# A change to a kernel

A Trainium2 kernel in raw Bass. Each change is traced through the code before it is run; then its result is given, and at the end why.

## The inputs

From the reference program:

~~~python
kernel_name = 'mk_xattn_ffn_d2_seqx_r8_0e7dd9'
~~~

The reference program's inputs, by name, type and shape:

~~~text
x: float32 [4, 256, 256]
ctx_1024: float32 [4, 256, 128]
L0_xattn_in_proj_w: float32 [256, 128]
L0_xattn_conv_w: float32 [256, 1, 4]
L0_xattn_conv_b: float32 [256]
L0_xattn_x_proj_w: float32 [40, 256]
L0_xattn_dt_proj_w: float32 [256, 8]
L0_xattn_dt_proj_b: float32 [256]
L0_xattn_A_log: float32 [256, 16]
L0_xattn_D: float32 [256]
L0_ffn_W_up: float32 [16, 448, 256]
L0_ffn_W_gate: float32 [16, 448, 256]
L0_ffn_W_down: float32 [16, 256, 448]
L0_ffn_gate_inp: float32 [16, 256]
L1_xattn_in_proj_w: float32 [256, 128]
L1_xattn_conv_w: float32 [256, 4]
L1_xattn_conv_b: float32 [256]
L1_xattn_x_proj_w: float32 [40, 256]
L1_xattn_dt_proj_w: float32 [256, 8]
L1_xattn_dt_proj_b: float32 [256]
L1_xattn_A_log: float32 [256, 16]
L1_xattn_D: float32 [256]
L1_ffn_w_gate: float32 [256, 64]
L1_ffn_w_shared_up: float32 [256, 128]
L1_ffn_w_shared_down: float32 [64, 256]
L1_ffn_w_up: float32 [64, 256, 64]
L1_ffn_w_down: float32 [64, 32, 256]
~~~

## The kernel

This version passes the check below. Parts that the changes do not touch are left out, as marked.

~~~python
from contextlib import ExitStack
import concourse.bass as bass
from concourse import mybir
ALU = mybir.AluOpType
ACT = mybir.ActivationFunctionType
F32 = mybir.dt.float32
F32R = mybir.dt.float32r
BF16 = mybir.dt.bfloat16
AX_X = mybir.AxisListType.X
P = 128
BANK = 512
class Stage:
    def __init__(self, sem):
        self.sem, self.n = sem, 0
    def mark(self, ins, by=1):
        ins.then_inc(self.sem, by)
        self.n += by
        return self.n
def build(nc, x, ctxT, in_projT, ssm_par, x_projT, dt_projT, gate0T, up0T, down0T,
          gate1T, sh_upT, sh_down, grp1, ident_in, sel3_in, tri_in, sel64_in, steps_in, out):
    NL = 2
    B, L = 4, 256
    TOK = B * L
    TT = TOK // P
    C = x.shape[1]
    KC = C // P
    DI = in_projT.shape[2]
    ND = DI // P
    NS = 16
    DR = dt_projT.shape[1]
    HALF = TOK // 2
# ... lines 32 to 43 left out
    NB = (TOPK0 * TOK + E0 * (P - 1)) // P
# ... lines 45 to 48 left out
    with ExitStack() as ctx:
# ... lines 50 to 58 left out
        xs = sb("xs", [P, TT, C])
        ctx_sb = sb("ctx_sb", [P, TOK])
        inp = sb("inp", [P, NL, DI])
        par = sb("par", [P, NL, ND, 8])
        hpar = sb("hpar", [P, NL, ND, 8])
        alog = sb("alog", [P, NL, ND, NS])
# ... lines 65 to 70 left out
        delta = sb("delta", [P, ND, TOK])
        bc3 = sb("bc3", [P, TOK], BF16)
        negA = sb("negA", [P, NL, ND, NS])
        diagD = sb("diagD", [P, ND, P])
        dtlo = sb("dtlo", [DR, TOK])
        t0 = sb("t0", [P, ND, TOK])
        t1 = sb("t1", [P, ND, TOK])
        dA = sb("dA", [P, RING, ND, HALF])
        dBu = sb("dBu", [P, RING, ND, HALF])
        hs = sb("hs", [P, RING, ND, HALF])
        hC = sb("hC", [P, RING, ND, HALF])
        xn_rows = hs[:, :, :, :].rearrange("p r d t -> p (r d t)").rearrange("p (j c) -> p j c", c=C)
        Csb = sb("Csb", [P, RING, HALF])
        Bsb = sb("Bsb", [P, RING, HALF])
        stats = sb("stats", [P, TT, 6])
        mv = sb("mv", [P, TT, 2])
        rstd = sb("rstd", [P, TT])
        expo = sb("expo", [P, TT])
        xnT = sb("xnT", [P, KC, TOK])
        gate_th = xnT
# ... lines 91 to 120 left out
        zero = ysb[:, 0, :]
        gb = [t.rearrange("p (j c) -> p j c", c=C) for t in
              (dA[:, :, :, :].rearrange("p r d t -> p (r d t)"), big, hC[:, :, :, :].rearrange("p r d t -> p (r d t)"),
               delta[:, :, :].rearrange("p d t -> p (d t)"))]
        xd = nc.dram_tensor("xd", ((NB + 1 + RING) * P, C), F32, kind="Internal").ap()
        yd = nc.dram_tensor("yd", (NB * P, C), F32, kind="Internal").ap()
        bcd = nc.dram_tensor("bcd", (2, STEPS + RING, HALF), F32, kind="Internal").ap()
        GR = 4
        GN = grp1.shape[2]
        with (nc.sbuf_tensor("ug0", [P, WR, KC, 2 * H0], F32) as ug0, nc.sbuf_tensor("dn0", [HP, WR, HK, C], F32) as dn0,
              nc.sbuf_tensor("u", [P, ND, TOK], F32) as u, nc.sbuf_tensor("du", [P, ND, TOK], F32) as du,
              nc.sbuf_tensor("y1", [P, ND, TOK], F32) as y1):
            xb = y1[:, 0, :]
            z0 = y1
        g1w = sb("g1w", [P, GR, GN])
        w_hi, w_lo = sb("w_hi", [P, RING, GN], F32R), sb("w_lo", [P, RING, GN], F32R)
        x_hi, x_lo = sb("x_hi", [P, KC, TOK], F32R), sb("x_lo", [P, KC, TOK], F32R)
        selr, w_of = sb("selr", [P, RING, P], F32R), sb("w_of", [P, TOK], F32R)
        h_hi, h_lo = sb("h_hi", [P, RING, BANK], F32R), sb("h_lo", [P, RING, BANK], F32R)
        s_par, s_ctx = sem("s_par"), sem("s_ctx")
        s_in = [sem(f"s_in{i}") for i in range(6)]
# ... lines 142 to 150 left out
        pe_s, act_s, dve_s, pool_s = Stage(sem("pe_s")), Stage(sem("act_s")), Stage(sem("dve_s")), Stage(sem("pool_s"))
# ... lines 152 to 154 left out
        hc_done, y_done = sem("hc_done"), sem("y_done")
        s_bcd = sem("s_bcd")
        s_b, s_c = ([sem(f"s_{n}{q}") for q in range(RING)] for n in "bc")
        w_loaded = sem("w_loaded")
        x_turned, xdT_ready = sem("x_turned"), sem("xdT_ready")
        up_done, th_done, p_done, h_done = sem("up_done"), sem("th_done"), sem("p_done"), sem("h_done")
        h_turned, hT_ready, dn_done, y_evac = sem("h_turned"), sem("hT_ready"), sem("dn_done"), sem("y_evac")
        da1, dbu1, scan1, hc1, add1 = (sem(n) for n in ("da1", "dbu1", "scan1", "hc1", "add1"))
        s_comb = sem("s_comb")
        g_g, g_v, g_w, g_th, g_p, g_q, g_h, g_dn, g_hhi, g_hlo, g_whi, g_wlo = (sem(f"g_{n}") for n in
            ("g", "v", "w", "th", "p", "q", "h", "dn", "hhi", "hlo", "whi", "wlo"))
        block = ctx.enter_context(nc.Block())
        x_t = x.rearrange("(j p) c -> p j c", p=P)
        out_t = out.rearrange("(j p) c -> p j c", p=P)
        def places(*names):
            return {n: i + 1 for i, n in enumerate(" ".join(names).split())}
# ... lines 171 to 185 stand in the diff
            return i * BODY + c
        def per(i, c, ring):
            return i * (BODY // ring) + c // ring
        BODIES = 2 * NS // BSTEP
        SLOTS = (NB - LEAD + BODY - 1) // BODY * BODY + LEAD
        def bodies(eng, body):
            for h in range(2):
                first = h * BODIES // 2
                with eng.Fori(first, first + BODIES // 2) as i:
                    body(i, h, (i - first) * BSTEP)
            with eng.Fori(BODIES, (SLOTS - LEAD) // BODY) as i:
                body(i, None, None)
        @block.sync
        def _(sp):
            sp.dma_start(ctx_sb[:, 0:HALF], ctxT[:, 0:HALF]).then_inc(s_in[0], 16)
# ... lines 201 to 212 stand in the diff
            sp.dma_start(gate1[:, :, :], gate1T).then_inc(s_in[4], 16)
            sp.dma_start(shu[:, :, :], sh_upT).then_inc(s_in[4], 16)
            sp.dma_start(shd[:, :], sh_down).then_inc(s_in[4], 16)
            sp.dma_start(steps[:, :], steps_in).then_inc(s_in[5], 16)
            sp.wait_ge(dve_s.sem, DVE["zero"])
            sp.dma_start(xd.rearrange("(b p) c -> p b c", p=P), zero[:, :].unsqueeze(1).to_broadcast([P, NB + 1 + RING, C])).then_inc(s_zero, 16)
            def load_expert(e, q):
                sp.dma_start(ug0[:, q, :, :], up0T[bass.ds(e, 1), :, :, :].rearrange("o p k n -> (o p) k n")).then_inc(s_w[q], 16)
                sp.dma_start(dn0[:, q, :, :], down0T[bass.ds(e, 1), :, :, :].rearrange("o p k n -> (o p) k n")).then_inc(s_w[q], 16)
            for q in range(WR):
                load_expert(q, q)
            sp.dma_start(yd.rearrange("(b p) c -> p b c", p=P), zero[:, :].unsqueeze(1).to_broadcast([P, NB, C])).then_inc(s_zero, 16)
            for q in range(WR):
                sp.wait_ge(s_w[q], 32)
                sp.sem_inc(w_loaded, 1)
            sp.wait_ge(dve_s.sem, DVE["blocks0"])
            for k in range(TOPK0):
                sp.wait_ge(s_scat[k], TT * 16)
                sp.sem_inc(ranks_in, 1)
            def next_expert(i, q):
                e = i * WR + q
                sp.wait_ge(dn_done, sp.value_load(end_i[0:1, bass.ds(e - WR, 1)], min_val=1, max_val=NB + 1))
                load_expert(e, q)
                sp.wait_ge(s_w[q], i * 32 + 32)
                sp.sem_inc(w_loaded, 1)
            with sp.Fori(1, E0 // WR) as i:
# ... lines 239 to 242 left out
            sp.wait_ge(dn_done, NB + 1)
            for q in range(GR):
                sp.dma_start(g1w[:, q, :], grp1[q]).then_inc(s_g1[q], 16)
            with sp.Fori(1, NG // GR) as i:
                for q in range(GR):
                    sp.wait_ge(g_wlo, i * GR + q - GR + 1)
                    sp.dma_start(g1w[:, q, :], grp1[bass.ds(i * GR + q, 1), :, :].rearrange("o p n -> (o p) n")).then_inc(s_g1[q], 16)
            for h in range(2):
                tiles = slice(h * TT // 2, (h + 1) * TT // 2)
                sp.wait_ge(dve_s.sem, DVE[f"out{h}"])
                sp.dma_start(out_t[:, tiles, :], xs[:, tiles, :]).then_inc(s_store, 16)
            sp.wait_ge(s_store, 32)
        @block.tensor
        def _(pe):
            def mark(ins, name):
                assert PE[name] == pe_s.n + 1, name
                pe_s.mark(ins)
            def project_in(k, h):
                for d in range(ND):
                    ins = pe.matmul(ps[:, 2 * d + h, :], inp[:, k, d * P:(d + 1) * P],
                                    ctx_sb[:, h * HALF:(h + 1) * HALF], start=True, stop=True)
                return ins
            def prep0():
                pe.wait_ge(s_in[0], 32)
# ... lines 267 to 269 left out
                pe.wait_ge(s_in[1], 48)
                for h in range(2):
                    pe.wait_ge(dve_s.sem, DVE[f"u0_{h}"])
                    for d in range(ND):
                        ins = pe.matmul(ps[:, 4 + h, :], xpr[:, 0, d, :], u[:, d, h * HALF:(h + 1) * HALF],
                                        start=(d == 0), stop=(d == ND - 1))
                    mark(ins, f"xdbl0_{h}")
                for h in range(2):
                    pe.wait_ge(act_s.sem, AC[f"bc0_{h}"])
                    for d in range(ND):
                        ins = pe.matmul(ps[:, 2 * d + h, :], dtp_w[:, 0, d * P:(d + 1) * P],
                                        dtlo[:, h * HALF:(h + 1) * HALF], start=True, stop=True)
                    mark(ins, f"dtp0_{h}")
            def xdbl1(h):
                pe.wait_ge(act_s.sem, AC["xdbl1_0"] if h else AC["th_u1_1"])
                pe.wait_ge(dve_s.sem, DVE["u1"])
                for d in range(ND):
                    ins = pe.matmul(ps[:, 7, :], xpr[:, 1, d, :], u[:, d, h * HALF:(h + 1) * HALF],
                                    start=(d == 0), stop=(d == ND - 1))
                mark(ins, f"xdbl1_{h}")
            def dtp1(d, h):
                before = ("xdbl1_1", "v1_0_0", "v1_0_1", "v1_1_0")[2 * d + h]
                pe.wait_ge(act_s.sem, AC[before])
                mark(pe.matmul(ps[:, 7, :], dtp_w[:, 1, d * P:(d + 1) * P], xb[0:DR, h * HALF:(h + 1) * HALF],
                               start=True, stop=True), f"dtp1_{d}_{h}")
            def rep(h, n, q, S):
                rhs = bc3[:, h * HALF:(h + 1) * HALF]
# ... lines 297 to 308 left out
            def mixer0():
                pe.wait_ge(dve_s.sem, DVE["consts"])
                pe.wait_ge(dve_s.sem, DVE["max0_1"])
                for h in range(2):
                    for d in range(ND):
                        ins = pe.matmul(ps[:, 2 * h + d, :], diagD[:, d, :],
                                        u[:, d, h * HALF:(h + 1) * HALF], start=True, stop=True)
                    mark(ins, f"y_init{h}")
                pe.wait_ge(dve_s.sem, DVE["bc0_1"])
# ... lines 318 to 331 left out
            def transpose_in(k):
                for h in range(2):
                    pe.wait_ge(dve_s.sem, DVE[f"yz{k}_{h}"])
                    for j in range(h * TT // 2, (h + 1) * TT // 2):
                        for d in range(ND):
                            ins = pe.transpose(ps[:, 4 + j // 2, (j % 2) * C + d * P:(j % 2) * C + (d + 1) * P],
                                               t0[:, d, j * P:(j + 1) * P], ident[:, :])
                    mark(ins, f"yT{k}_{h}")
                for h in range(2):
                    pe.wait_ge(dve_s.sem, DVE[f"xn{k}_{h}"])
# ... lines 342 to 347 left out
            def logits(k, gate, E):
                pe.wait_ge(s_in[4], 6 * 16)
                for h in range(2):
                    pe.wait_ge(act_s.sem, AC[f"xnT{k}_{h}"])
# ... lines 352 to 413 left out
            def ffn0():
                prepare = {(1, 1): (xdbl1, 0), (2, 0): (xdbl1, 1), (2, 1): (dtp1, 0, 0), (3, 0): (dtp1, 0, 1),
                           (3, 1): (dtp1, 1, 0), (4, 0): (dtp1, 1, 1)}
                def also(s, at):
                    if (s, at) in prepare:
                        prepare[s, at][0](*prepare[s, at][1:])
                pe.wait_ge(dve_s.sem, DVE["blocks0"])
                pe.wait_ge(act_s.sem, AC["xin1"])
# ... lines 422 to 435 left out
            def shared_up1():
                for h in range(2):
                    for c in range(KC):
                        ins = pe.matmul(ps[:, 6 + h, :], shu[:, c, :], xnT[:, c, h * HALF:(h + 1) * HALF],
                                        start=(c == 0), stop=(c == KC - 1))
                    mark(ins, f"sh_up{h}")
            def shared_down1():
                for h in range(2):
                    pe.wait_ge(dve_s.sem, DVE[f"sh_h{h}"])
# ... lines 445 to 449 left out
            def parts(dst, a_hi, a_lo, b_hi, b_lo, where, start):
                for m, (at_a, at_b) in enumerate(where):
                    for p, (a, b) in enumerate(((a_hi, b_hi), (a_hi, b_lo), (a_lo, b_hi))):
# ... lines 453 to 455 left out
            def up1(q, h, n):
                if n is not None:
                    pe.wait_ge(g_p, n)
                for part, done in ((0, g_g), (1, g_v)):
                    if part == 1 and n is not None:
                        pe.wait_ge(g_q, n)
                    ins = parts(ps[:, 4 + part, :], w_hi, w_lo, x_hi, x_lo,
                                [((slice(None), q % RING, slice((2 * c + part) * P, (2 * c + part + 1) * P)),
                                  (slice(None), c, slice(h * HALF, (h + 1) * HALF))) for c in range(KC)], True)
# ... lines 465 to 467 left out
                pe.matmul(ps[:, 6, :], selr[:, q % RING, :], w_of[:, h * HALF:(h + 1) * HALF],
                          start=True, stop=True).then_inc(g_w, 1)
            def down1(q, h, n):
                pe.wait_ge(g_hlo, n)
                for t in range(4):
                    j = 4 * h + t
                    ins = parts(ps[:, j // 2, (j % 2) * C:(j % 2 + 1) * C], h_hi, h_lo, w_hi, w_lo,
                                [((slice(None), h, slice(t * P, (t + 1) * P)),
                                  (slice(None), q % RING, slice(4 * P, 4 * P + C)))], False)
                ins.then_inc(g_dn, 1)
            def ffn1():
                pe.wait_ge(pool_s.sem, POOL["xlo1_1"])
                pe.wait_ge(dve_s.sem, DVE["wlo1_1"])
# ... lines 481 to 493 left out
            def earlier(k, E):
                pe.wait_ge(dve_s.sem, DVE[f"sel{k}"])
# ... lines 496 to 512 left out
            mark(project_in(1, 1), "xin1")
# ... lines 514 to 519 left out
            pe.wait_ge(dve_s.sem, DVE["route1"])
# ... lines 521 to 523 left out
                                       w2x[:, 4 * h + j, :, :].rearrange("p a e -> p (a e)"), ident[:, :])
                mark(ins, f"wT1_{h}")
            ffn1()
        @block.scalar
        def _(act):
            def mark(ins, name):
                assert AC[name] == act_s.n + 1, name
                act_s.mark(ins)
            def prep0():
                halves = [slice(h * HALF, (h + 1) * HALF) for h in range(2)]
                act.wait_ge(dve_s.sem, DVE["hpar"])
                for h, t in enumerate(halves):
                    act.wait_ge(pe_s.sem, PE[f"xin0_{h}"])
                    for d in range(ND):
                        ins = act.activation(u[:, d, t], ps[:, 2 * d + h, :], ACT.Identity, scale=hpar[:, 0, d, 3:4],
                                             bias=hpar[:, 0, d, 4:5])
                    mark(ins, f"tap0_{h}")
                for h, t in enumerate(halves):
                    act.wait_ge(dve_s.sem, DVE[f"conv0_{h}"])
                    mark(act.activation(t0[:, :, t], u[:, :, t], ACT.Tanh), f"th_u0_{h}")
                for h, t in enumerate(halves):
                    act.wait_ge(pe_s.sem, PE[f"xdbl0_{h}"])
                    act.activation(dtlo[:, t], ps[0:DR, 4 + h, :], ACT.Copy)
                    mark(act.activation(bc3[:, t], ps[:, 4 + h, :], ACT.Copy), f"bc0_{h}")
                for h, t in enumerate(halves):
                    act.wait_ge(pe_s.sem, PE[f"dtp0_{h}"])
                    for d in range(ND):
                        ins = act.activation(t1[:, d, t], ps[:, 2 * d + h, :], ACT.Abs, bias=par[:, 0, d, 5:6])
# ... lines 552 to 564 stand in the diff
                            n = j * RING + q
                            S = n + base
                            act.wait_ge(scan_done, S + 1)
                            decay(0, h, n, q).then_inc(da_ready, 1)
                            act.wait_ge(c_ready, S + 1)
                            act.wait_ge(hc_done, S + 1)
                            act.activation(Csb[:, q, :], ps[:, 6 + q, :], ACT.Copy).then_inc(csb_ready, 1)
            def decay(k, h, n, q):
                for d in range(ND):
                    ins = act.activation(
                        dA[:, q, d, :].rearrange("p (b l) -> p b l", b=2)[:, :, 1:L],
                        delta[:, d, h * HALF:(h + 1) * HALF].rearrange("p (b l) -> p b l", b=2)[:, :, 1:L],
                        ACT.Exp, scale=negA[:, k, d, bass.ds(n, 1)])
                return ins
            def take_xn(k):
                for h in range(2):
# ... lines 581 to 590 stand in the diff
            mixer0()
            take_xn(0)
            act.wait_ge(dve_s.sem, DVE["lsub0"])
            mark(act.activation(r0[:, :, :].rearrange("p j e -> p (j e)")[:, 0:TT * E0],
                                r1[:, :, :].rearrange("p j e -> p (j e)")[:, 0:TT * E0], ACT.Exp), "ex0")
            def take_xin1():
                act.wait_ge(pe_s.sem, PE["xin1"])
                mark(act.activation(t0[:, :, :].rearrange("p d (h t) -> p (d h) t", h=2), ps[:, 0:4, :], ACT.Copy), "xin1")
            def tanh_u1(d):
                act.wait_ge(dve_s.sem, DVE[f"conv1_{d}"])
                mark(act.activation(t1[:, d, :], u[:, d, :], ACT.Tanh), f"th_u1_{d}")
            def take_xdbl1(h):
                act.wait_ge(pe_s.sem, PE[f"xdbl1_{h}"])
                mark(act.activation(xb[:, h * HALF:(h + 1) * HALF], ps[:, 7, :], ACT.Copy), f"xdbl1_{h}")
            def take_dtp1(d, h):
                act.wait_ge(pe_s.sem, PE[f"dtp1_{d}_{h}"])
                mark(act.activation(delta[:, d, h * HALF:(h + 1) * HALF], ps[:, 7, :], ACT.Identity,
                                    bias=par[:, 1, d, 5:6]), f"v1_{d}_{h}")
            def exp1(d):
                act.wait_ge(act_s.sem, AC[f"v1_{d}_1"])
                mark(act.activation(t1[:, d, :], delta[:, d, :], ACT.Abs), f"abs1_{d}")
                act.wait_ge(act_s.sem, AC[f"abs1_{d}"])
                mark(act.activation(t0[:, d, :], t1[:, d, :], ACT.Exp, scale=-1.0), f"e1_{d}")
            def ln1():
                act.wait_ge(act_s.sem, AC["e1_1"])
                mark(act.activation(t1[:, :, :], t0[:, :, :], ACT.Ln, bias=1.0), "ln1")
            def y_start1(d):
                act.wait_ge(s_bcd, 4 * 16)
                act.wait_ge(pe_s.sem, PE["dtp1_1_1"])
                mark(act.activation(y1[:, d, :], u[:, d, :], ACT.Copy, scale=par[:, 1, d, 6:7]), f"y1_{d}")
# ... lines 621 to 624 left out
            def gate(i, c):
# ... lines 626 to 630 left out
                act.activation(th[:, c % 2, 0:H0], ps[:, 2 + c % 2, 0:H0], ACT.Tanh, scale=0.5).then_inc(th_done, 1)
# ... lines 632 to 654 left out
            def load_row(row, t, q):
                dst, done = ((Bsb, s_b), (Csb, s_c))[row]
                act.dma_start(dst[:, q, :], bcd[row, bass.ds(t, 1), :].to_broadcast([P, HALF])).then_inc(done[q], 16)
# ... lines 658 to 675 left out
            prepare = {(0, 1): [(tanh_u1, 0)], (1, 0): [(tanh_u1, 1)], (1, 1): [(take_xdbl1, 0)], (2, 0): [(take_xdbl1, 1)],
# ... lines 677 to 679 left out
            def also(s, at):
                for f, *where in prepare.get((s, at), ()):
# ... lines 682 to 686 left out
            act.wait_ge(dve_s.sem, DVE["blocks0"])
# ... lines 688 to 703 left out
            act.wait_ge(dve_s.sem, DVE["delta1"])
# ... lines 705 to 719 left out
            for h in range(2):
                t = slice(h * HALF, (h + 1) * HALF)
                act.wait_ge(dve_s.sem, DVE[f"zh1_{h}"])
                mark(act.activation(t1[:, :, t], t0[:, :, t], ACT.Tanh), f"zth1_{h}")
            take_xn(1)
            for h in range(2):
                t = slice(h * HALF, (h + 1) * HALF)
                act.wait_ge(act_s.sem, AC[f"xnT1_{h}"])
                mark(act.activation(x_hi[:, :, t], xnT[:, :, t], ACT.Copy), f"xhi1_{h}")
            for h in range(2):
                act.wait_ge(pe_s.sem, PE[f"logit1_{h}"])
                mark(act.activation(r0[:, 4 * h:4 * h + 4, :].rearrange("p j e -> p (j e)"), ps[:, 4 + h, 0:4 * E1],
                                    ACT.Exp, scale=-1.0), f"ex1_{h}")
            for h in range(2):
                act.wait_ge(pe_s.sem, PE[f"sh_up{h}"])
                mark(act.activation(th[P // 2:P, h, :], ps[P // 2:P, 6 + h, :], ACT.Tanh, scale=0.5), f"sh_th{h}")
            for h in range(2):
                act.wait_ge(pe_s.sem, PE[f"wT1_{h}"])
                mark(act.activation(w_of[:, h * HALF:(h + 1) * HALF], ps[:, 6 + h, :], ACT.Copy), f"whi1_{h}")
            def half_group(h, n):
                act.wait_ge(g_g, n + 1)
                act.wait_ge(g_p, n + 1)
                act.activation(th[:, h, :], ps[:, 4, :], ACT.Tanh, scale=0.5).then_inc(g_th, 1)
# ... lines 743 to 752 left out
                group(0, q)
            with act.Fori(1, NG // GR - 1) as i:
                for q in range(GR):
                    group(i, q)
            last = NG // GR - 1
            for q in range(GR - 1):
                group(last, q)
            for h in range(2):
                half_group(h, (NG - 1) * 2 + h)
        @block.gpsimd
        def _(pool):
            for q in range(RING):
                for d in range(ND):
                    ins = pool.memset(dA[:, q, d, :].rearrange("p (b l) -> p b l", b=2)[:, :, 0:1], 0.0)
            pool.memset(expo[:, :], -0.5)
            pool.memset(first0[:, :, :], 1.0)
            pool.memset(first1[:, :, :], 1.0).then_inc(pool_s.sem, 1)
# ... lines 770 to 775 stand in the diff
                                          Csb[:, q, :].unsqueeze(1).to_broadcast([P, ND, HALF]), ALU.mult)
            rstd_of("zstat0")
            pool.wait_ge(act_s.sem, AC["zth0"])
# ... lines 779 to 784 stand in the diff
                    pool.wait_ge(scan_done, S + RING + 1)
                    pool.wait_ge(csb_ready, S + RING + 1)
                    pool.wait_ge(y_done, S + 1)
                    times_c(q).then_inc(hc_done, 1)
            for h in range(2):
                rstd_of(f"nstat0_{h}", slice(4 * h, 4 * h + 4))
            pool.wait_ge(dve_s.sem, DVE["slots0"])
            pool.wait_ge(s_zero, 32)
            for k in range(TOPK0):
                for j in range(TT):
                    pool.indirect_dma_start(xd, bass.IndirectOffsetOnAxis(ap=slot_u[:, k, j:j + 1], axis=0),
                                            xn_rows[:, j, :], None).then_inc(s_scat[k], 16)
            pool.wait_ge(act_s.sem, AC["xdbl1_1"])
            for row in range(2):
                src = xb[32 + NS * row:32 + NS * (row + 1)]
                pool.dma_start(bcd[row, 0:STEPS].rearrange("(h n) t -> n h t", h=2),
                               src.rearrange("n (h t) -> n h t", h=2)).then_inc(s_bcd, 16)
                pool.dma_start(bcd[row, STEPS:STEPS + RING], src[0:RING, 0:HALF]).then_inc(s_bcd, 16)
            pool.sem_inc(hc1, RING)
            pool.wait_ge(act_s.sem, AC["y1_1"])
            for h in range(2):
                with pool.Fori(0, NS // RING) as i:
                    for q in range(RING):
# ... lines 808 to 812 left out
                        y = y1[:, :, h * HALF:(h + 1) * HALF]
                        pool.tensor_tensor(y, y, hC[:, q, :, :], ALU.add).then_inc(add1, 1)
                        pool.wait_ge(add1, t + 1)
            pool.sem_inc(pool_s.sem, 1)
# ... lines 817 to 826 left out
            for h in range(2):
                rstd_of(f"nstat1_{h}", slice(4 * h, 4 * h + 4))
            for h in range(2):
                t = slice(h * HALF, (h + 1) * HALF)
                pool.wait_ge(act_s.sem, AC[f"xhi1_{h}"])
                pool.tensor_tensor(x_lo[:, :, t], xnT[:, :, t], x_hi[:, :, t].bitcast(F32), ALU.subtract).then_inc(pool_s.sem, 1)
            with pool.Fori(0, NG // GR) as i:
                for q in range(GR):
                    pool.wait_ge(g_whi, i * GR + q + 1)
                    pool.tensor_tensor(w_lo[:, q % RING, :], g1w[:, q, :], w_hi[:, q % RING, :].bitcast(F32), ALU.subtract).then_inc(g_wlo, 1)
        @block.vector
        def _(dve):
            dch = Stage(sem("dch"))
            def link(ins):
                dch.mark(ins)
                dve.wait_ge(dch.sem, dch.n)
            def mark(ins, name, wait=False):
                assert DVE[name] == dve_s.n + 1, name
                dve_s.mark(ins)
                if wait:
                    dve.wait_ge(dve_s.sem, dve_s.n)
            def taps(k, d, dst, src):
                for s in range(1, 4):
                    ins = dve.scalar_tensor_tensor(dst[:, :, s:L], src[:, :, 0:L - s], hpar[:, k, d, 3 - s:4 - s],
                                                   dst[:, :, s:L], ALU.mult, ALU.add)
                    if s < 3:
                        link(ins)
# ... lines 854 to 877 stand in the diff
                    mark(dve.tensor_tensor(bc3[96:P, t], du[96:P, 0, t], bc3[96:P, t], ALU.subtract), f"bc0_{h}")
                for h, t in enumerate(halves):
                    dve.wait_ge(act_s.sem, AC[f"abs0_{h}"])
                    for d in range(ND):
                        ins = dve.tensor_scalar(delta[:, d, t], ps[:, 2 * d + h, :], par[:, 0, d, 5:6], 0.0, ALU.add, ALU.max)
                    mark(ins, f"max0_{h}")
# ... lines 884 to 899 stand in the diff
                    ins = dve.scalar_tensor_tensor(u[:, d, :], t1[:, d, :], 1.0, u[:, d, :], ALU.add, ALU.mult)
                mark(ins, "u1")
            def w1(d):
                dve.wait_ge(act_s.sem, AC[f"e1_{d}"])
                link(dve.tensor_scalar(du[:, d, :], t0[:, d, :], 1.0, None, ALU.add))
                mark(dve.scalar_tensor_tensor(du[:, d, :], du[:, d, :], 1.0, t0[:, d, :], ALU.subtract, ALU.subtract), f"w1_{d}", True)
            def delta1():
                dve.wait_ge(act_s.sem, AC["ln1"])
                link(dve.tensor_tensor(t1[:, :, :], t1[:, :, :], du[:, :, :], ALU.subtract))
                mark(dve.scalar_tensor_tensor(delta[:, :, :], delta[:, :, :], 0.0, t1[:, :, :], ALU.max, ALU.add), "delta1", True)
            def du1():
                mark(dve.tensor_tensor(du[:, :, :], delta[:, :, :], u[:, :, :], ALU.mult), "du1", True)
            def constants():
                dve.wait_ge(s_in[2], 32)
                for d in range(ND):
                    dve.tensor_scalar(diagD[:, d, :], ident[:, :], par[:, 0, d, 6:7], None, ALU.mult)
                dve.wait_ge(act_s.sem, AC["negA"])
# ... lines 917 to 923 stand in the diff
            def scan(q):
                return dve.tensor_tensor_scan(hs[:, q, :, :].rearrange("p a b -> p (a b)"),
                                              dA[:, q, :, :].rearrange("p a b -> p (a b)"),
# ... lines 927 to 932 stand in the diff
                            S = j * RING + q + base
                            dve.wait_ge(b_ready, S + 1)
                            drive(h, q, ps[:, 4 + q, :]).then_inc(dbu_done, 1)
                            dve.wait_ge(da_ready, S + 1)
                            dve.wait_ge(dbu_done, S + RING + 1)
                            dve.wait_ge(hc_done, S + 1)
                            scan(q).then_inc(scan_done, 1)
            def norm_stats(name, tiles, seen=0):
                for j in tiles[seen:]:
                    ins = dve.bn_stats(stats[:, j, :], xs[:, j, :])
                link(ins)
                for j in tiles:
                    ins = dve.bn_aggr(mv[:, j, :], stats[:, j, :])
                link(ins)
                v = mv[:, tiles[0]:tiles[-1] + 1, 1]
                mark(dve.tensor_scalar(v, v, EPS, None, ALU.add), name)
            def half_norm(z, j):
                return dve.tensor_scalar(z[:, j % 2, (j // 2) * L:(j // 2 + 1) * L], xs[:, j, :], mv[:, j, 0:1],
                                         rstd[:, j:j + 1], ALU.subtract, ALU.mult)
            def times_gate0():
                dve.wait_ge(pe_s.sem, PE["y_all0"])
                dve.wait_ge(pool_s.sem, POOL["G0"])
                for h in range(2):
                    t = slice(h * HALF, (h + 1) * HALF)
                    mark(dve.tensor_tensor(t0[:, :, t], ps[:, 2 * h:2 * h + 2, :], gate_th[:, :, t], ALU.mult), f"yz0_{h}")
            def times_gate1():
                dve.wait_ge(pool_s.sem, POOL["zr1"])
                link(dve.tensor_scalar(rstd[:, :], rstd[:, :], 0.5, None, ALU.mult))
                for h in range(2):
                    for j in range(4 * h, 4 * h + 4):
                        ins = half_norm(t0, j)
                    mark(ins, f"zh1_{h}", True)
                dve.wait_ge(pool_s.sem, POOL["y1"])
                for h in range(2):
                    t = slice(h * HALF, (h + 1) * HALF)
                    link(dve.tensor_tensor(y1[:, :, t], y1[:, :, t], t0[:, :, t], ALU.mult))
                    dve.wait_ge(act_s.sem, AC[f"zth1_{h}"])
                    mark(dve.scalar_tensor_tensor(t0[:, :, t], t1[:, :, t], 1.0, y1[:, :, t], ALU.add, ALU.mult), f"yz1_{h}")
            def norm_out(k):
                xf = xs[:, :, :].rearrange("p j c -> p (j c)")
                for h in range(2):
# ... lines 974 to 976 left out
                    norm_stats(f"nstat{k}_{h}", range(4 * h, 4 * h + 4))
                for h in range(2):
                    dve.wait_ge(pool_s.sem, POOL[f"nr{k}_{h}"])
                    for j in range(4 * h, 4 * h + 4):
                        ins = dve.tensor_scalar(xn_rows[:, j, :], xs[:, j, :], mv[:, j, 0:1],
                                                rstd[:, j:j + 1], ALU.subtract, ALU.mult)
# ... lines 983 to 987 left out
            def pick(score, E, top, tiles=slice(0, TT)):
# ... lines 989 to 997 left out
                at = slice(tiles.start * E, tiles.stop * E)
# ... lines 999 to 1004 left out
            mark(dve.memset(zero[:, :], 0.0), "zero")
            dve.wait_ge(s_par, 16)
            mark(dve.tensor_scalar(hpar[:, :, :, :], par[:, :, :, :], 0.5, None, ALU.mult), "hpar", True)
# ... lines 1008 to 1017 left out
            mark(dve.tensor_tensor(by_e(r1, E0), l0, top8[:, :, 0:1].to_broadcast([P, TT, E0]), ALU.subtract), "lsub0")
            mark(dve.tensor_copy(flat(maskb, E0), flat(r2, E0)), "sel0")
# ... lines 1020 to 1027 left out
            dve.wait_ge(s_in[5], 16)
# ... lines 1029 to 1037 left out
            link(dve.tensor_tensor(startb[:, :], endb[:, :], nblk[:, :], ALU.subtract))
# ... lines 1039 to 1044 left out
            mark(dve.tensor_copy(slot_u[:, :, :].rearrange("p k j -> p (k j)"), sf), "slots0")
# ... lines 1046 to 1064 left out
            mark(dve.tensor_scalar(end_i[:, :], endb[0:1, :], 1.0, None, ALU.add), "blocks0")
            dve.wait_ge(act_s.sem, AC["ex0"])
# ... lines 1067 to 1071 left out
            mark(dve.tensor_reduce(wk[:, :, :].rearrange("p k j -> p (k j)"), by_sum, AX_X, ALU.add), "route0", True)
# ... lines 1073 to 1076 left out
                    return
                dve.wait_ge(th_done, nth(i, c) + 1)
                dve.scalar_tensor_tensor(pg[:, c % 2, 0:H0], th[:, c % 2, 0:H0], 1.0, ps[:, 2 + c % 2, 0:H0],
                                         ALU.add, ALU.mult).then_inc(p_done, 1)
                dve.wait_ge(p_done, nth(i, c) + 1)
                if c >= RING or not isinstance(i, int):
                    dve.wait_ge(h_turned, nth(i, c) - RING + 1)
                dve.scalar_tensor_tensor(hx[:, c % 2, 0:H0], pg[:, c % 2, 0:H0], 0.5, ps[:, c % 2, 0:H0],
                                         ALU.mult, ALU.mult).then_inc(h_done, 1)
            def body(i, h, n):
                for r in range(BODY):
                    if h is not None:
                        t = i * BSTEP + r
                        dve.wait_ge(s_b[r % RING], (i * (BSTEP // RING) + r // RING) * 16 + 16)
                        drive(h, r % 2, Bsb[:, r % 2, :]).then_inc(dbu1, 1)
                        dve.wait_ge(dbu1, t + RING + 1)
                        dve.wait_ge(da1, t + 1)
# ... lines 1094 to 1100 stand in the diff
                hidden(0, s)
                for f, *where in prepare.get(s, ()):
                    f(*where)
            dve.wait_ge(ranks_in, TOPK0)
            bodies(dve, body)
            for k in range(TOPK0):
                if k < TOPK0 - 1:
                    dve.wait_ge(s_gk[k], TT * 16)
                for j in range(TT):
                    if k == TOPK0 - 1:
                        dve.wait_ge(s_gj[j], 16)
                    if k:
                        dve.wait_ge(s_comb, (k - 1) * TT + j + 1)
                    dve.scalar_tensor_tensor(xs[:, j, :], gb[k][:, j, :], wk[:, k, j:j + 1], xs[:, j, :],
                                             ALU.mult, ALU.add).then_inc(s_comb, 1)
                    if k == TOPK0 - 1 and j:
                        dve.wait_ge(s_comb, k * TT + j)
                        dve.bn_stats(stats[:, j - 1, :], xs[:, j - 1, :])
            dve.wait_ge(s_comb, TT * TOPK0)
            norm_stats("zstat1", range(TT), TT - 1)
            times_gate1()
            norm_out(1)
            for h in range(2):
                tiles = slice(4 * h, 4 * h + 4)
                dve.wait_ge(act_s.sem, AC[f"ex1_{h}"])
# ... lines 1126 to 1129 left out
            for h in range(2):
                dve.wait_ge(act_s.sem, AC[f"sh_th{h}"])
# ... lines 1132 to 1142 left out
            for h in range(2):
                t = slice(h * HALF, (h + 1) * HALF)
                dve.wait_ge(act_s.sem, AC[f"whi1_{h}"])
                mark(dve.tensor_tensor(w_of[E1:P, t], ps[E1:P, 6 + h, :], w_of[E1:P, t].bitcast(F32), ALU.subtract), f"wlo1_{h}")
            for s in (g_p, g_q, g_h):
                dve.sem_inc(s, 1)
            with dve.Fori(0, NG) as i:
                for h in range(2):
# ... lines 1151 to 1160 left out
                    dve.tensor_tensor(h_lo[:, h, :], hT[:, h, :], h_hi[:, h, :].bitcast(F32), ALU.subtract).then_inc(g_hlo, 1)
            xf = xs[:, :, :].rearrange("p j c -> p (j c)")
# ... lines 1163 to 1166 left out
def lay_out(inp):
# ... lines 1168 to 1172 left out
    B, L, C = x.shape
# ... lines 1174 to 1177 left out
    for k in range(2):
# ... lines 1179 to 1183 left out
        for d in range(2):
            r = slice(d * P, (d + 1) * P)
# ... lines 1186 to 1243 left out
~~~

## The check

Each version is built for the chip and then run in the instruction-level simulator with its race detector on. The run must end, and the outputs must be finite and agree with the reference within bounds. A version can fail by a data race, a semaphore race, a deadlock, NaN or inf, wrong values, a read of memory that it has not written, or a refusal by the build. The simulator fills memory that was never written with NaN and refuses most reads of bytes that still belong to an earlier tile.

## Change 1, to the kernel above

~~~diff
--- before.py
+++ after.py
@@ -171,15 +171,15 @@
         PE = places("xin0_0 xin0_1 xdbl0_0 xdbl0_1 dtp0_0 dtp0_1 y_init0 y_init1 y_all0 yT0_0 yT0_1 xnT0_0 xnT0_1 logit0_0 logit0_1 pos0 xin1",
                     "xdbl1_0 xdbl1_1 dtp1_0_0 dtp1_0_1 dtp1_1_0 dtp1_1_1",
                     "yT1_0 yT1_1 xnT1_0 xnT1_1 logit1_0 logit1_1 sh_up0 sh_up1 pos1 sh_dn0 sh_dn1 wT1_0 wT1_1")
-        AC = places("negA tap0_0 tap0_1 th_u0_0 th_u0_1 bc0_0 bc0_1 abs0_0 e0_0 abs0_1 e0_1 zth0 ln0_0 ln0_1 xnT0_0 xnT0_1 ex0 xin1 th_u1_0 th_u1_1 xdbl1_0 xdbl1_1",
+        AC = places("negA tap0_0 tap0_1 th_u0_0 th_u0_1 bc0_0 bc0_1 abs0_0 e0_0 zth0 abs0_1 e0_1 ln0_0 ln0_1 negA1 xnT0_0 xnT0_1 ex0 xin1 th_u1_0 th_u1_1 xdbl1_0 xdbl1_1",
                     "v1_0_0 v1_0_1 v1_1_0 abs1_0 e1_0 v1_1_1 abs1_1 e1_1 y1_0 ln1 y1_1",
                     "zth1_0 zth1_1 xnT1_0 xnT1_1 xhi1_0 xhi1_1 ex1_0 ex1_1 sh_th0 sh_th1 whi1_0 whi1_1")
-        DVE = places("zero hpar conv0_0 conv0_1 consts u0_0 u0_1 zstat0 zh0 bc0_0 bc0_1 max0_0 w0_0 max0_1 w0_1",
-                     "delta0_0 du0_0 delta0_1 du0_1 yz0_0 yz0_1 nstat0_0 nstat0_1 xn0_0 xn0_1",
-                     "lsub0 sel0 slots0 blocks0 route0 conv1_0 conv1_1 u1 w1_0 w1_1 delta1 du1",
+        DVE = places("zero hpar conv0_0 conv0_1 u0_0 u0_1 zstat0 consts bc0_0 zh0 bc0_1 max0_0 w0_0 max0_1 w0_1",
+                     "delta0_0 du0_0 yz0_0 yz0_1 nstat0_0 nstat0_1 xn0_0 xn0_1",
+                     "lsub0 sel0 slots0 blocks0 route0 conv1_0 conv1_1 u1 negA1 w1_0 w1_1 delta1 du1",
                      "zstat1 zh1_0 zh1_1 yz1_0 yz1_1 nstat1_0 nstat1_1 xn1_0 xn1_1 sel1 sh_h0 sh_h1 route1",
                     "wlo1_0 wlo1_1 out0 out1")
-        POOL = places("zero zr0 zth_z G0 nr0_0 nr0_1 y1 zr1 nr1_0 nr1_1 xlo1_0 xlo1_1")
+        POOL = places("zero zr0 zth_z G0 l0_1 delta0_1 du0_1 nr0_0 nr0_1 y1 zr1 nr1_0 nr1_1 xlo1_0 xlo1_1")
         def has(i, c):
             return not isinstance(i, int) or 0 <= BODY * i + c < NB
         def nth(i, c):
@@ -201,12 +201,12 @@
             sp.dma_start(inp[:, :, :], in_projT.rearrange("k p d -> p k d")).then_inc(s_in[0], 16)
             sp.dma_start(par[:, :, :, :], ssm_par[:, :, :, 0:8]).then_inc(s_par, 16)
             sp.dma_start(ctx_sb[:, HALF:TOK], ctxT[:, HALF:TOK]).then_inc(s_ctx, 16)
+            sp.dma_start(xs[:, :, :], x_t).then_inc(s_in[3], 16)
             sp.dma_start(alog[:, :, :, :], ssm_par[:, :, :, 8:8 + NS]).then_inc(s_in[1], 16)
             sp.dma_start(xpr[:, :, :, :], x_projT).then_inc(s_in[1], 16)
             sp.dma_start(dtp_w[:, :, :], dt_projT.rearrange("k r d -> r k d")).then_inc(s_in[1], 16)
             sp.dma_start(ident[:, :], ident_in).then_inc(s_in[2], 16)
             sp.dma_start(sel3[:, :], sel3_in).then_inc(s_in[2], 16)
-            sp.dma_start(xs[:, :, :], x_t).then_inc(s_in[3], 16)
             sp.dma_start(tri[:, :, :], tri_in).then_inc(s_in[4], 16)
             sp.dma_start(sel64[:, :], sel64_in).then_inc(s_in[4], 16)
             sp.dma_start(gate0[:, :, :], gate0T).then_inc(s_in[4], 16)
@@ -552,13 +552,16 @@
                     mark(ins, f"abs0_{h}")
                     act.wait_ge(act_s.sem, AC[f"abs0_{h}"])
                     mark(act.activation(t0[:, :, t], t1[:, :, t], ACT.Exp, scale=-1.0), f"e0_{h}")
-                act.wait_ge(dve_s.sem, DVE["zh0"])
-                mark(act.activation(gate_th[:, :, :], z0[:, :, :], ACT.Tanh), "zth0")
+                    if h == 0:
+                        act.wait_ge(dve_s.sem, DVE["zh0"])
+                        mark(act.activation(gate_th[:, :, :], z0[:, :, :], ACT.Tanh), "zth0")
                 for h, t in enumerate(halves):
                     act.wait_ge(act_s.sem, AC[f"e0_{h}"])
                     mark(act.activation(t1[:, :, t], t0[:, :, t], ACT.Ln, bias=1.0), f"ln0_{h}")
             def mixer0():
                 for h in range(2):
+                    if h == 1:
+                        act.wait_ge(pool_s.sem, POOL["delta0_1"])
                     base = h * NS
                     with act.Fori(0, NS // RING) as j:
                         for q in range(RING):
@@ -581,10 +584,11 @@
                     act.wait_ge(pe_s.sem, PE[f"xnT{k}_{h}"])
                     mark(act.activation(xnT[:, :, h * HALF:(h + 1) * HALF], ps[:, 2 * h:2 * h + 2, :], ACT.Copy), f"xnT{k}_{h}")
             act.wait_ge(s_in[1], 48)
-            ins = act.activation(negA[:, :, :, :], alog[:, :, :, :], ACT.Exp)
+            ins = act.activation(negA[:, 0, :, :], alog[:, 0, :, :], ACT.Exp)
             mark(ins, "negA")
             prep0()
-            act.wait_ge(dve_s.sem, DVE["du0_1"])
+            mark(act.activation(negA[:, 1, :, :], alog[:, 1, :, :], ACT.Exp), "negA1")
+            act.wait_ge(dve_s.sem, DVE["delta0_0"])
             act.sem_inc(csb_ready, RING)
             act.wait_ge(dve_s.sem, DVE["consts"])
             act.wait_ge(pool_s.sem, POOL["zero"])
@@ -770,6 +774,7 @@
             pool.sem_inc(hc_done, RING)
             def rstd_of(stat, tiles=slice(0, TT)):
                 pool.wait_ge(dve_s.sem, DVE[stat])
+                pool.wait_ge(pool_s.sem, POOL["zero"])
                 pool.tensor_tensor(rstd[:, tiles], mv[:, tiles, 1], expo[:, tiles], ALU.pow).then_inc(pool_s.sem, 1)
             def times_c(q):
                 return pool.tensor_tensor(hC[:, q, :, :], hs[:, q, :, :],
@@ -779,6 +784,14 @@
             pool.tensor_tensor(gate_th[:, :, :], gate_th[:, :, :], z0[:, :, :], ALU.mult).then_inc(pool_s.sem, 1)
             pool.wait_ge(pool_s.sem, POOL["zth_z"])
             pool.tensor_tensor(gate_th[:, :, :], gate_th[:, :, :], z0[:, :, :], ALU.add).then_inc(pool_s.sem, 1)
+            t = slice(HALF, TOK)
+            pool.wait_ge(dve_s.sem, DVE["w0_1"])
+            pool.wait_ge(act_s.sem, AC["ln0_1"])
+            pool.tensor_tensor(t1[:, :, t], t1[:, :, t], du[:, :, t], ALU.subtract).then_inc(pool_s.sem, 1)
+            pool.wait_ge(pool_s.sem, POOL["l0_1"])
+            pool.tensor_tensor(delta[:, :, t], delta[:, :, t], t1[:, :, t], ALU.add).then_inc(pool_s.sem, 1)
+            pool.wait_ge(pool_s.sem, POOL["delta0_1"])
+            pool.tensor_tensor(du[:, :, t], delta[:, :, t], u[:, :, t], ALU.mult).then_inc(pool_s.sem, 1)
             with pool.Fori(0, STEPS // RING) as i:
                 for q in range(RING):
                     S = i * RING + q
@@ -854,24 +867,27 @@
                 return ins
             halves = [slice(h * HALF, (h + 1) * HALF) for h in range(2)]
             def prep0():
+                dve.wait_ge(s_in[3], 16)
+                for j in range(TT // 2):
+                    dve.bn_stats(stats[:, j, :], xs[:, j, :])
                 for h, t in enumerate(halves):
                     dve.wait_ge(act_s.sem, AC[f"tap0_{h}"])
                     for d in range(ND):
                         ins = taps(0, d, u[:, d, t].rearrange("p (b l) -> p b l", b=2),
                                    ps[:, 2 * d + h, :].rearrange("p (b l) -> p b l", b=2))
                     mark(ins, f"conv0_{h}")
-                constants()
                 for h, t in enumerate(halves):
                     dve.wait_ge(act_s.sem, AC[f"th_u0_{h}"])
                     mark(dve.scalar_tensor_tensor(u[:, :, t], t0[:, :, t], 1.0, u[:, :, t], ALU.add, ALU.mult), f"u0_{h}")
-                dve.wait_ge(s_in[3], 16)
-                norm_stats("zstat0", range(TT))
-                dve.wait_ge(pool_s.sem, POOL["zr0"])
-                link(dve.tensor_scalar(rstd[:, :], rstd[:, :], 0.5, None, ALU.mult))
-                for j in range(TT):
-                    ins = half_norm(z0, j)
-                mark(ins, "zh0")
+                norm_stats("zstat0", range(TT), TT // 2)
+                constants()
                 for h, t in enumerate(halves):
+                    if h == 1:
+                        dve.wait_ge(pool_s.sem, POOL["zr0"])
+                        link(dve.tensor_scalar(rstd[:, :], rstd[:, :], 0.5, None, ALU.mult))
+                        for j in range(TT):
+                            ins = half_norm(z0, j)
+                        mark(ins, "zh0")
                     dve.wait_ge(act_s.sem, AC[f"bc0_{h}"])
                     link(dve.tensor_tensor(du[64:P, 0, t], ps[64:P, 4 + h, :], bc3[64:P, t], ALU.subtract))
                     link(dve.tensor_copy(bc3[64:P, t], du[64:P, 0, t]))
@@ -884,16 +900,19 @@
                     dve.wait_ge(act_s.sem, AC[f"e0_{h}"])
                     link(dve.tensor_scalar(du[:, :, t], t0[:, :, t], 1.0, None, ALU.add))
                     mark(dve.scalar_tensor_tensor(du[:, :, t], du[:, :, t], 1.0, t0[:, :, t], ALU.subtract, ALU.subtract), f"w0_{h}")
-                for h, t in enumerate(halves):
-                    dve.wait_ge(act_s.sem, AC[f"ln0_{h}"])
-                    link(dve.tensor_tensor(t1[:, :, t], t1[:, :, t], du[:, :, t], ALU.subtract))
-                    mark(dve.tensor_tensor(delta[:, :, t], delta[:, :, t], t1[:, :, t], ALU.add), f"delta0_{h}", True)
-                    mark(dve.tensor_tensor(du[:, :, t], delta[:, :, t], u[:, :, t], ALU.mult), f"du0_{h}")
+                t = halves[0]
+                dve.wait_ge(act_s.sem, AC["ln0_0"])
+                link(dve.tensor_tensor(t1[:, :, t], t1[:, :, t], du[:, :, t], ALU.subtract))
+                mark(dve.tensor_tensor(delta[:, :, t], delta[:, :, t], t1[:, :, t], ALU.add), "delta0_0", True)
+                mark(dve.tensor_tensor(du[:, :, t], delta[:, :, t], u[:, :, t], ALU.mult), "du0_0", True)
             def conv1(d):
                 dve.wait_ge(act_s.sem, AC["xin1"])
                 dst, src = (a[:, d, :].rearrange("p (b l) -> p b l", b=B) for a in (u, t0))
                 link(dve.tensor_scalar(dst, src, hpar[:, 1, d, 3:4], hpar[:, 1, d, 4:5], ALU.mult, ALU.add))
                 mark(taps(1, d, dst, src), f"conv1_{d}")
+            def negA1():
+                dve.wait_ge(act_s.sem, AC["negA1"])
+                mark(dve.tensor_scalar(negA[:, 1, :, :], negA[:, 1, :, :], -1.0, None, ALU.mult), "negA1")
             def u1():
                 for d in range(ND):
                     dve.wait_ge(act_s.sem, AC[f"th_u1_{d}"])
@@ -917,7 +936,7 @@
                 dve.wait_ge(pool_s.sem, POOL["zero"])
                 dve.memset(first0[:, :, 0:1], 0.0)
                 dve.memset(first1[:, :, 0:1], 0.0)
-                mark(dve.tensor_scalar(negA[:, :, :, :], negA[:, :, :, :], -1.0, None, ALU.mult), "consts")
+                mark(dve.tensor_scalar(negA[:, 0, :, :], negA[:, 0, :, :], -1.0, None, ALU.mult), "consts")
             def drive(h, q, row):
                 return dve.tensor_tensor(dBu[:, q, :, :], du[:, :, h * HALF:(h + 1) * HALF],
                                          row.unsqueeze(1).to_broadcast([P, ND, HALF]), ALU.mult)
@@ -927,6 +946,8 @@
                                               dBu[:, q, :, :].rearrange("p a b -> p (a b)"), 0.0, ALU.mult, ALU.add)
             def mixer0():
                 for h in range(2):
+                    if h == 1:
+                        dve.wait_ge(pool_s.sem, POOL["du0_1"])
                     base = h * NS
                     with dve.Fori(0, NS // RING) as j:
                         for q in range(RING):
@@ -1094,7 +1115,7 @@
                         dve.wait_ge(hc1, t + 1)
                         scan(r % 2).then_inc(scan1, 1)
                     hidden(i, r + LEAD)
-            prepare = {1: [(u1,)], 4: [(w1, 0)], 5: [(w1, 1)], 6: [(delta1,), (du1,)]}
+            prepare = {1: [(u1,)], 2: [(negA1,)], 4: [(w1, 0)], 5: [(w1, 1)], 6: [(delta1,), (du1,)]}
             for d in range(ND):
                 conv1(d)
             for s in range(LEAD):
~~~

### Trace

1. The hunks, in order.
- `places`: ACT gains `negA1` and moves `zth0`. DVE moves `consts`, `zstat0`, `zh0`, loses `delta0_1`/`du0_1` and gains `negA1`. POOL gains `l0_1 delta0_1 du0_1`.
- sync: the `xs` load moves ahead of three `s_in[1]` loads.
- ACT prep0: the `zth0` tanh moves between `e0_0` and `abs0_1`. ACT mixer0 waits on POOL `delta0_1` at h=1. negA is split by layer, and the wait before `csb_ready` becomes `delta0_0`.
- Pool: `rstd_of` gains a wait, and three tensor_tensors handle half 1 of t1, delta and du.
- DVE: half of the bn_stats come first, constants come later, `zh0` sits inside the bc0 loop, only half 0 of delta/du remains, there is a new `negA1`, and mixer0 waits on POOL `du0_1`.

2. Do the tables match the code order? `mark` asserts it on ACT and DVE. ACT emits negA(1), tap0_0, tap0_1, th_u0_0, th_u0_1, bc0_0, bc0_1(7), abs0_0, e0_0, zth0(10), abs0_1, e0_1, ln0_0, ln0_1(14), then `negA1`(15). The table agrees. DVE emits zero, hpar, conv0_0, conv0_1, u0_0, u0_1(6), zstat0, consts(8), bc0_0, zh0(10), bc0_1, max0_0, w0_0, max0_1, w0_1(15), delta0_0, du0_0(17), then yz0. The printed context keeps max/w in one loop, so this agrees too.

3. Pool has no assertion, so it is counted by hand. The memset group gives 1, `rstd_of("zstat0")` 2, zth_z 3, G0 4, then t1 5, delta 6, du 7, nr0_0 8, nr0_1 9. The table reads zero zr0 zth_z G0 l0_1 delta0_1 du0_1 nr0_0 nr0_1. The values match.

4. Late DVE names: `prepare = {1: [(u1,)], 2: [(negA1,)], 4: ...}` emits u1, negA1, w1_0, w1_1, delta1, du1. The table has the same order. `LEAD` is not printed, but key 6 must already be reached for `delta1`, so key 2 is reached.

5. Could the moved `zth0` close a cycle? ACT, after e0_0, waits `DVE["zh0"]`. DVE reaches zh0 after bc0_0 (AC bc0_0, place 6, issued earlier) and POOL `zr0`. Pool needs `zstat0` and `zero`. zstat0 needs xs and follows u0_1, which needs th_u0_1 at AC 5. Nothing there needs ACT beyond place 6, except PE xdbl0, which needs only u0. DVE then goes on to bc0_1 and max0_0, which wait on ACT's bc0_1 and abs0_0, already issued. `constants()` waits AC negA (1), s_in[2] and POOL zero. No cycle.

6. `dve.wait_ge(s_in[3], 16)` now blocks DVE before the taps. The `xs` DMA stands on sync before `sp.wait_ge(dve_s.sem, DVE["zero"])` and itself waits for nothing. It completes, and `zero` and `hpar` are marked before prep0's first needed result. The s_in[1] total is still three loads, 48.

7. Half 1 on Pool: who writes each input before it is read? `t1[:, :, t] - du[:, :, t]`: t1 comes from ACT Ln `ln0_1`, and du from DVE `w0_1`; both are waited for. delta's half 1 comes from `max0_1`, DVE place 14, before w0_1 at 15, so it is covered. u's half 1 comes from `u0_1`, place 6. Between the Pool instructions stand waits on l0_1 and delta0_1, as the Trainium skill's GPSIMD page asks of dependent Pool instructions. All operands are SBUF F32 of shape [P, ND, HALF], and no PSUM is touched, which that engine could not reach.

8. Who reads these? `drive(h, ...)` at h=1 reads du half 1 behind `dve.wait_ge(pool_s.sem, POOL["du0_1"])`. ACT `decay(0, 1, ...)` reads delta half 1 behind `POOL["delta0_1"]`. Does any h=0 trip touch half 1? `delta[:, d, h * HALF:(h + 1) * HALF]` with h=0 covers only the first half. Is there a prologue running decays ahead? ACT waits scan_done S+1 while Pool waits S+RING+1, so scan_done starts at RING and decay S belongs to trip S. With S = 0, the middle S = 15 (still h=0) and S = 16 (first of h=1), the wait falls ahead of S = 16. Closed.

9. Half 0: ACT now starts at `delta0_0`, which suffices for decay h=0. DVE drive reads du half 0, written on the same engine. The Vector page warns that a same-engine read-after-write is not safe by itself; here `"du0_0", True` adds the wait, and `"delta0_0", True` does the same for du0_0's read of delta.

10. Does mixing Pool before its mixer loop hang? Pool needs w0_1 and ln0_1, both before ACT and DVE mixer0. No Pool wait there depends on mixer progress.

11. Later overwrites. ln0_1 reads t0 half 1, and DVE formerly waited for it directly. Now `times_gate0` writes t0 after DVE's wait for du0_1, which follows Pool's wait for ln0_1. That order holds. conv1 overwrites u, read by Pool's du0_1, and again comes after DVE's wait. `th_u1_0` writes t1 after DVE conv1_0, also after it. The w1 write of du comes later still.

12. negA layer 0: ACT Exp, then DVE consts in place, then ACT waits consts. Layer 1: ACT Exp `negA1` from alog, loaded by s_in[1]; DVE waits `AC["negA1"]`, multiplies by -1 and marks. ACT's layer-1 decay follows `act.wait_ge(dve_s.sem, DVE["delta1"])`, place after negA1. Layer slices are disjoint bytes, so ACT's layer-1 write beside DVE's layer-0 access does not overlap. The decay lines themselves are left out, but the wait is printed ahead of the remaining stages.

13. bn_stats: tiles 0 to 3 are written early, 4 to 7 in `norm_stats(..., TT // 2)`, with `link` on the last. DVE is a strict FIFO, so the wait on the last covers the first four before bn_aggr. half_norm reads column 0 of mv, which `link(ins)` closed after bn_aggr, while the unlinked zstat0 write touches column 1 only. rstd is awaited by zr0 and its halving is linked.

14. PSUM: DVE bc0_h reads bank 4+h after ACT bc0_h. max0_h reads banks h and 2+h after abs0_h. PE y_init waits max0_1 and consts; the bank 4 and 5 reuse stands after bc0_1. At zth0 neither engine touches PSUM for it, so shifting it creates no new pair on one bank.

15. z0 is y1: zh0 writes it, zth0 and Pool's two G0 steps read it, and xb writes much later. gate_th is xnT, first written by zth0; times_gate0 waits G0, place 4. `rstd_of`'s added wait for `zero` orders expo's memset and is met at once.

16. Weighing: the riskiest new access is Pool's write of du and delta half 1 beside the consumers. It is closed by `dve.wait_ge(pool_s.sem, POOL["du0_1"])` and `act.wait_ge(pool_s.sem, POOL["delta0_1"])`. The arithmetic is the same on another engine. Remaining doubt lies in unprinted uses of the removed DVE names `du0_1` and `delta0_1`. The forecast is a pass.

Verdict before the run: it passes the check (chance of passing: 90 in 100).

### Result

The version passed the check.

## Why change 1 passed

A near version failed with a data race:

~~~text
RaceCondition: Single-core race (core 0)
READ(expo) without proper synchronization with prior op WRITE(expo) which is Pool instruction #9, but this READ is only synchronized with Pool instructions through #4.
Prior Instruction I-4645 :  PL Memset out=[dt.float32@expo_set:[[8, 128], [1, 8]]] mode=Const constant=3204448256 
Current Instruction I-4650 :  PL TensorTensor wait:S[dve_s]>=3 out=[dt.float32@rstd_set:[[8, 128], [1, 8]]] in=[dt.float32@mv_set+1:[[16, 128], [2, 8]], dt.float32@expo_set:[[8, 128], [1, 8]]] op=AluOpType.pow  update:S[pool_s]++1
~~~

From that version to this one (the hunks that bear on the fault; 5 others are left out):

~~~diff
--- before.py
+++ after.py
@@ -774,4 +775,5 @@
             def rstd_of(stat, tiles=slice(0, TT)):
                 pool.wait_ge(dve_s.sem, DVE[stat])
+                pool.wait_ge(pool_s.sem, POOL["zero"])
                 pool.tensor_tensor(rstd[:, tiles], mv[:, tiles, 1], expo[:, tiles], ALU.pow).then_inc(pool_s.sem, 1)
             def times_c(q):
~~~

The change moves `zstat0` ahead of `consts` on DVE, and that is where the order could most easily break. Pool's `rstd_of` reads `expo`, which Pool itself memsets earlier. Before the change, `constants()` ran before `norm_stats("zstat0", range(TT))`, and its `dve.wait_ge(pool_s.sem, POOL["zero"])` put Pool's memsets ahead of the `zstat0` mark. Pool's wait on that mark therefore carried the order back to Pool.

In the near version `zstat0` is DVE place 3, before `consts`. The message shows exactly this: I-4650 waits only `S[dve_s]>=3`, and the memset I-4645 of `expo` is not covered.

This version still marks `zstat0` (7) before `consts` (8), so reordering DVE did not restore the old path. The line that keeps it right is `pool.wait_ge(pool_s.sem, POOL["zero"])` in `rstd_of`; the increment sits on the later `first1` memset. The rule, from the message, is that Pool program order alone does not satisfy the checker for a dependent Pool read. The GPSIMD page asks for a semaphore where a different core wrote the partitions.

The moved half-1 work is ordered by `POOL["delta0_1"]` and `POOL["du0_1"]`.

On a chip. No chip run of this version is shown, and a pass in the simulator leaves that open.

The trace in hindsight. The forecast was right. Step 15 holds the deciding point, `rstd_of`'s wait that "orders expo's memset", but it does not say that the old order came through `constants()` and was lost when `zstat0` moved ahead. Step 16 ranks the du/delta hand-over as riskiest; both accesses are closed.

Step 5 is false where it says "PE xdbl0, which needs only u0": PE also has `pe.wait_ge(s_in[1], 48)`. Those loads wait on nothing later, so no cycle arises. Step 7 overstates the GPSIMD page: it asks for a wait where a different core wrote the partitions, not between all dependent Pool instructions, and these three instructions all start at partition 0. The waits are still there.

Steps 4, 8, 11 and 12 rest partly on left-out lines: the value of `LEAD`, the seeding of `scan_done`, the DVE call order and the layer-1 decay. The pass settles, in the simulator, the doubt about unprinted uses of the removed DVE names.

To carry over. When a change moves a producer's mark ahead of another wait on that engine, check whether consumers relied on that wait to order other buffers, including the consumer engine's own earlier Pool writes, and find the direct wait that replaces it.
